# A change to a kernel

A Trainium2 kernel in raw Bass. Each change is traced through the code before it is run; then its result is given, and at the end why.

## The inputs

From the reference program:

~~~python
kernel_name = 'mk_xattn_seq_d1_seqx_r2_015b94'
~~~

The reference program's inputs, by name, type and shape:

~~~text
x: float32 [2, 2048, 640]
ctx_2048: float32 [2, 77, 1024]
L0_xattn_Wq: float32 [640, 640]
L0_xattn_Wk: float32 [640, 1024]
L0_xattn_Wv: float32 [640, 1024]
L0_xattn_Wk_ip: float32 [640, 1024]
L0_xattn_Wv_ip: float32 [640, 1024]
L0_xattn_Wo: float32 [640, 640]
L0_xattn_bo: float32 [640]
~~~

## The kernel

This version passes the check below. Parts that the changes do not touch are left out, as marked.

~~~python
import numpy as np
from contextlib import ExitStack
import concourse.bass as bass
from concourse import mybir
F32 = mybir.dt.float32
F32R = mybir.dt.float32r
F16 = mybir.dt.float16
ALU = mybir.AluOpType
ACT = mybir.ActivationFunctionType
AX_X = mybir.AxisListType.X
HEADS = 20
P = 128
TB = 512
def xattn_kernel(nc, x, ctx, wq, wk, wv, wo, bo, out):
    NB, _, G, _ = x.shape
    C = G * P
    HG = HEADS // G
    D = C // HEADS
    CC = ctx.shape[1]
    BL = ctx.shape[2]
    B = 2
    L = BL // B
    BPB = NB // B
    NU = NB * G
    TT = TB // P
    SCALE = float(D) ** -0.5
    TINY = 1e-30
    WARM_UP = 8
    RS = 3
    KR = 3 * D + 1
    def exists(t):
        return not isinstance(t, int) or 0 <= t < NB
    def shift(t, g, n):
        return t + (g + n) // G, (g + n) % G
    def nth(t, g):
        return t * G + g
    def slot_uses(t, g):
        return t * len(range(g % RS, G, RS)) + g // RS + 1
    def slot_before(t, g):
        back = next(n for n in range(1, 2 * G) if (g - n) % G % RS == g % RS)
        return shift(t, g, -back)
    def out_tiles(t, g):
        if isinstance(t, int):
            if (t, g) == (NB - 1, G - 2):
                return [(NB - 2, G - 3), (NB - 2, G - 2)]
            if (t, g) == (NB - 1, G - 1):
                return [(NB - 2, G - 1)]
            if t >= NB or (t, g) < (1, 1):
                return []
        return [(t - 1, g - 1) if g >= 1 else (t - 2, G - 1)]
    def filling(t, g):
        return isinstance(t, int) and t * G + g <= G
    def value_group(t, g):
        return (nth(t, g) + 1,) if isinstance(t, int) and -1 <= nth(t, g) < G - 1 else ()
    def query_group(t, g):
        return (nth(t, g) + 3,) if isinstance(t, int) and -2 <= nth(t, g) < G - 3 else ()
    def wo_chunks(t, g):
        return {0: (0, 1), G - 1: ()}.get(g, (g + 1,)) if isinstance(t, int) and t == 0 else ()
    def is_last(t):
        return isinstance(t, int) and t == NB - 1
    def x_split_at(t, g):
        if g != 3 or (isinstance(t, int) and not 1 <= t < NB - 1):
            return None
        return t + 1
    def attn_split_at(t, g):
        if isinstance(t, int) and (t, g) == (NB - 1, G - 1):
            return NB - 1, (0, 1, 2)
        if isinstance(t, int) and t == NB:
            return NB - 1, (3, 4) if g == 0 else ()
        return (t - 1, range(G)) if g == 0 and exists(t - 1) else (t, ())
    def run(engine, step, first, end):
        for g in (G - 2, G - 1):
            step(-1, g)
        for t in range(first):
            for g in range(G):
                step(t, g)
        with engine.Fori(first, end) as t:
            for g in range(G):
                step(t, g)
        for t in range(end, NB):
            for g in range(G):
                step(t, g)
        step(NB, 0)
    LOOP = (2, NB - 2)
    LOOP_PE = (BPB + 1, NB - 1)
    DVE_CHUNKS, POOL_CHUNKS = (1, 3), (0, 2, 4)
    DVE_HEADS, POOL_HEADS = (0,), (1, 2, 3)
    TOP_ACT, TOP_DVE = (0, 1, 2), (3,)
    with ExitStack() as stack:
        def sb(name, shape, dt, into=stack):
            return into.enter_context(nc.sbuf_tensor(name, shape, dt))
        def sem(name):
            return stack.enter_context(nc.semaphore(name))
        def sems(name, n):
            return [sem(f"{name}{i}") for i in range(n)]
# ... lines 96 to 107 left out
        v_scale = sb("v_scale", [P, G], F32)
        v_inv = sb("v_inv", [P, G], F32)
        bias = sb("bias", [P, G], F32)
        ident = sb("ident", [P, P], F32)
        ones = sb("ones", [L, D], F16)
        x_f = sb("x_f", [P, G, TB], F32)
        x_hi = sb("x_hi", [P, G, TB], F32R)
        x_lo = sb("x_lo", [P, G, TB], F32R)
# ... lines 116 to 122 left out
            k_hi = sb("k_hi", [P, G, BL], F32R, start_up)
            k_lo = sb("k_lo", [P, G, BL], F32R, start_up)
        p_f = sb("p_f", [L, HG, TB], F32)
        p_hi = sb("p_hi", [L, HG, TB], F16)
        p_lo = sb("p_lo", [L, HG, TB], F16)
        rden = sb("rden", [P, TB], F32)
        attn = sb("attn", [P, G, TB], F32)
        with ExitStack() as start_up:
            wv_sb = sb("wv_sb", [P, G, CC * P], F32, start_up)
            ctx_sb = sb("ctx_sb", [P, CC, BL], F32, start_up)
            vT = sb("vT", [P, BL], F32, start_up)
        attn_hi = sb("attn_hi", [P, G, TB], F32R)
        attn_lo = sb("attn_lo", [P, G, TB], F32R)
        x_res = sb("x_res", [P, RS, TB], F32)
        out_sb = sb("out_sb", [P, RS, TB], F32)
        def bank(name):
            return stack.enter_context(nc.psum_tensor(name, [P, 512], F32))
        ps_q, ps_o, ps_pv, ps_den = bank("ps_q"), bank("ps_o"), bank("ps_pv"), bank("ps_den")
# ... lines 141 to 145 left out
        ps_last = [ps_q, ps_m[0], ps_m[1], ps_o, ps_s[0]]
        def out_bank(t, k):
            if is_last(t):
                return ps_last[k]
            return ps_q if isinstance(t, int) and (t, k) == (NB - 2, G - 2) else ps_o
# ... lines 151 to 157 left out
        zero_done, const_done = sem("zero_done"), sem("const_done")
        kproj_done, khi_done, klo_done, diag_done = sem("kproj_done"), sem("khi_done"), sem("klo_done"), sem("diag_done")
# ... lines 160 to 165 left out
        PACK = 16 * (2 * HG + 1)
        ms_done, max_done, mT_done, mT_copied = sem("ms_done"), sem("max_done"), sem("mT_done"), sem("mT_copied")
        s_done, pf_done, phi_done = sem("s_done"), sem("pf_done"), sem("phi_done")
        plo_dve, plo_pool = sem("plo_dve"), sem("plo_pool")
        pv_done, rden_done, norm_done = sem("pv_done"), sem("rden_done"), sem("norm_done")
        ahi_done, alo_dve, alo_pool = sem("ahi_done"), sem("alo_dve"), sem("alo_pool")
        o_chunks, outs_done = sem("o_chunks"), sem("outs_done")
        res_in, out_in = sems("res_in", RS), sems("out_in", RS)
# ... lines 174 to 176 left out
        def _(sp):
            def load_x(t, chunks):
                for c in chunks:
                    if exists(t - 1):
                        sp.wait_ge(q_chunks, G * nth(t - 1, 0) + c + 1)
                    sp.dma_start(x_f[:, c, :], x[t, :, c, :]).then_inc(x_in[c], 16)
            for c in range(CC):
# ... lines 184 to 186 left out
            for g in range(G):
                sp.dma_start(wq_sb[:, g, :], wq[:, g, :]).then_inc(wq_in[g], 16)
                if g == 0:
                    load_x(0, range(G))
                    sp.dma_start(bias[:, :], bo).then_inc(bias_in, 16)
                sp.dma_start(wv_sb[:, g, :], wv[:, g, :]).then_inc(wv_in[g], 16)
            sp.wait_ge(klo_done, G)
            for i in range(HG):
                sp.dma_start(k_packed[2 * D:3 * D, :, i, :].bitcast(F32),
                             k_lo[D * i:D * (i + 1), :, :].bitcast(F32)).then_inc(kpack_in, 16)
            def load_max(t, g):
                sp.wait_ge(mT_copied, nth(t, g) + 1)
                sp.dma_start(q_packed[3 * D:KR, g % RS, :, :].bitcast(F32).rearrange("o i (a c) -> o (i a) c", c=P),
                             mxT[:, g % RS, :].bitcast(F32)).then_inc(pack_in[g % RS], 16)
            def pack_q(t, g):
                for row, src, done in ((2 * D, q_hi, qhi_done), (D, q_lo, qlo_done)):
                    sp.wait_ge(done, nth(t, g) + 1)
                    for i in range(HG):
                        sp.dma_start(q_packed[row:row + D, g % RS, i, :].bitcast(F32),
                                     src[D * i:D * (i + 1), g % RS, :].bitcast(F32)).then_inc(pack_in[g % RS], 16)
            def step(t, g):
                if exists(shift(t, g, 1)[0]):
                    load_max(*shift(t, g, 1))
                xt = t + 2 if g == G - 1 else t + 1
                if exists(xt) and not (isinstance(xt, int) and xt == 0):
                    early = isinstance(xt, int) and xt == 1
                    load_x(xt, ({G - 1: (0, 1), 0: (2, 3), 1: (4,)} if early else
                                {G - 1: (0,), 0: (1,), 1: (2,), 2: (3, 4)}).get(g, ()))
                for c in wo_chunks(t, g):
                    sp.dma_start(wo_sb[:, c, :], wo[:, c, :]).then_inc(wo_in[c], 16)
                if exists(shift(t, g, 2)[0]):
                    pack_q(*shift(t, g, 2))
            run(sp, step, *LOOP)
        @block.gpsimd
        def _(pool):
            nc.gpsimd.memset(k_diag[:, :, :, :].bitcast(F32), 0.0).then_inc(const_done, 1)
            pool.wait_ge(const_done, 1)
            nc.gpsimd.memset(k_packed[3 * D:KR, :, :, :].bitcast(F32), -1.0).then_inc(const_done, 1)
            pool.wait_ge(const_done, 2)
            nc.gpsimd.memset(ones[:, :], 1.0).then_inc(const_done, 1)
            pool.wait_ge(const_done, 3)
            nc.gpsimd.memset(ident[:, :], 0.0).then_inc(zero_done, 1)
            pool.wait_ge(zero_done, 1)
            nc.gpsimd.affine_select(out=ident[:, :], in_=ident[:, :], compare_op=ALU.not_equal, fill=1.0,
                                    base=0, pattern=[[-1, P]], channel_multiplier=1).then_inc(const_done, 1)
            def x_low(t, chunks):
                for c in chunks:
                    pool.wait_ge(xhi_done, G * t + c + 1)
                    nc.gpsimd.tensor_tensor(x_lo[:, c, :], x_f[:, c, :], x_hi[:, c, :].bitcast(F32),
                                            ALU.subtract).then_inc(xlo_pool, 1)
            def p_low(t, g, i):
                pool.wait_ge(phi_done, HG * nth(t, g) + i + 1)
                pool.wait_ge(pf_done, HG * nth(t, g) + i + 1)
                if exists(shift(t, g, -1)[0]):
                    pool.wait_ge(pv_done, nth(t, g))
                nc.gpsimd.tensor_tensor(p_lo[:, i, :], p_f[:, i, :], p_hi[:, i, :],
                                        ALU.subtract).then_inc(plo_pool, 1)
            def attn_low(t, chunks):
                for c in chunks:
                    pool.wait_ge(ahi_done, G * t + c + 1)
                    nc.gpsimd.tensor_tensor(attn_lo[:, c, :], attn[:, c, :], attn_hi[:, c, :].bitcast(F32),
                                            ALU.subtract).then_inc(alo_pool, 1)
            x_low(0, POOL_CHUNKS)
            for i in range(HG):
                pool.wait_ge(khi_done, G)
                if i >= 1:
                    pool.wait_ge(ktop_done, i)
                nc.gpsimd.tensor_copy(k_packed[0:D, :, i, :],
                                      k_hi[D * i:D * (i + 1), :, :].bitcast(F32)).then_inc(ktop_done, 1)
            def wo_low(c):
                pool.wait_ge(wo_hi_done, c + 1)
                nc.gpsimd.tensor_tensor(wo_lo[:, c, :], wo_sb[:, c, :], wo_hi[:, c, :].bitcast(F32),
                                        ALU.subtract).then_inc(wo_lo_done, 1)
            def step(t, g):
                xt, (at, chunks) = x_split_at(t, g), attn_split_at(t, g)
                mine = [c for c in POOL_CHUNKS if c in chunks]
                if xt is not None:
                    x_low(xt, POOL_CHUNKS[:2])
                if exists(t):
                    p_low(t, g, 1)
                if xt is not None:
                    x_low(xt, POOL_CHUNKS[2:])
                attn_low(at, mine[:1])
                if exists(t):
                    p_low(t, g, 2)
                    p_low(t, g, 3)
                attn_low(at, mine[1:])
                if isinstance(t, int) and (t, g) == (0, 2):
                    x_low(1, POOL_CHUNKS)
                for c in wo_chunks(*shift(t, g, -1)):
                    wo_low(c)
            run(pool, step, *LOOP)
        @block.scalar
        def _(act):
            def x_high(t, chunks):
                for c in chunks:
                    act.wait_ge(x_in[c], 16 * (t + 1))
                    if exists(t - 1):
                        act.wait_ge(q_chunks, G * nth(t - 1, G - 1) + c + 1)
                    nc.scalar.copy(x_hi[:, c, :], x_f[:, c, :]).then_inc(xhi_done, 1)
            def start_k():
                for g in range(G):
                    act.wait_ge(kproj_done, g + 1)
                    nc.scalar.copy(k_hi[:, g, :], ps_k[g][:, 0:BL]).then_inc(khi_done, 1)
            def diagonal_k(b, heads):
                act.wait_ge(const_done, 1)
                act.wait_ge(khi_done, G)
                for i in heads:
                    rows = slice(D * i, D * (i + 1))
                    nc.scalar.copy(k_diag[rows, :, b, L * i:L * (i + 1)],
                                   k_hi[rows, :, L * b:L * (b + 1)].bitcast(F32)).then_inc(diag_done, 1)
            def w_high(w_in, w_sb, w_hi, done, chunks):
                for c in chunks:
                    act.wait_ge(w_in[c], 16)
                    nc.scalar.copy(w_hi[:, c, :], w_sb[:, c, :]).then_inc(done, 1)
            def v_high(g):
                act.wait_ge(vtr_done, B * (g + 1))
                nc.scalar.copy(v_hi[:, :, P * g:P * (g + 1)],
                               ps_vt.rearrange("l (b c) -> l b c", b=B)).then_inc(vhi_done, 1)
            def q_high(t, g):
                act.wait_ge(q_chunks, G * (nth(t, g) + 1))
                if exists(slot_before(t, g)[0]):
                    act.wait_ge(s_done, HG * (nth(*slot_before(t, g)) + 1))
                nc.scalar.copy(q_hi[:, g % RS, :], ps_q[:, :]).then_inc(qhi_done, 1)
            def q_top(t, g):
                act.wait_ge(qhi_done, nth(t, g) + 1)
                for i in TOP_ACT:
                    nc.scalar.copy(q_packed[0:D, g % RS, i, :],
                                   q_hi[D * i:D * (i + 1), g % RS, :].bitcast(F32)).then_inc(qtop_act, 1)
            def attn_high(t, chunks):
                for c in chunks:
                    act.wait_ge(norm_done, G * t + c + 1)
                    if exists(t - 1):
                        act.wait_ge(o_chunks, G * nth(t - 1, G - 1) + c + 1)
                    nc.scalar.copy(attn_hi[:, c, :], attn[:, c, :]).then_inc(ahi_done, 1)
            def exponentials(t, g, i):
                act.wait_ge(s_done, HG * nth(t, g) + i + 1)
                if exists(shift(t, g, -1)[0]):
                    if i in DVE_HEADS:
                        act.wait_ge(plo_dve, len(DVE_HEADS) * (nth(t, g) - 1) + DVE_HEADS.index(i) + 1)
                    else:
                        act.wait_ge(plo_pool, len(POOL_HEADS) * (nth(t, g) - 1) + POOL_HEADS.index(i) + 1)
                nc.scalar.activation(p_f[:, i, :], ps_s[i % 2][0:L, :], ACT.Exp,
                                     scale=SCALE).then_inc(pf_done, 1)
                if exists(shift(t, g, -1)[0]):
                    act.wait_ge(pv_done, nth(t, g))
                nc.scalar.activation(p_hi[:, i, :], ps_s[i % 2][0:L, :], ACT.Exp,
                                     scale=SCALE).then_inc(phi_done, 1)
            def copy_max(t, g):
                act.wait_ge(mT_done, nth(t, g) + 1)
                if exists(slot_before(t, g)[0]):
                    act.wait_ge(s_done, HG * (nth(*slot_before(t, g)) + 1))
                nc.scalar.copy(mxT[:, g % RS, :], ps_mT).then_inc(mT_copied, 1)
            def load_residual(t, k):
                if is_last(t):
                    return
                if exists(slot_before(t, k)[0]):
                    act.wait_ge(outs_done, nth(*slot_before(t, k)) + 1)
                act.dma_start(x_res[:, k % RS, :], x[t, :, k, :]).then_inc(res_in[k % RS], 16)
            def store(t, k):
                act.wait_ge(outs_done, nth(t, k) + 1)
                if is_last(t):
                    act.dma_start(out[t, k], x_f[:, k, :]).then_inc(last_in, 16)
                    return
                act.dma_start(out[t, k], out_sb[:, k % RS, :]).then_inc(out_in[k % RS], 16)
            w_high(wq_in, wq_sb, wq_hi, wq_hi_done, (0,))
            x_high(0, range(G))
            start_k()
            diagonal_k(0, range(HG))
            def step(t, g):
                xt, (at, chunks) = x_split_at(t, g), attn_split_at(t, g)
                if xt is not None:
                    x_high(xt, range(0, 3))
                if exists(t):
                    exponentials(t, g, 0)
                    exponentials(t, g, 1)
                for tile in out_tiles(*shift(t, g, -1)):
                    store(*tile)
                if xt is not None:
                    x_high(xt, range(3, G))
                attn_high(at, [c for c in (0, 1) if c in chunks])
                if exists(t):
                    exponentials(t, g, 2)
                for v in value_group(t, g):
                    v_high(v)
                if exists(shift(t, g, 1)[0]):
                    copy_max(*shift(t, g, 1))
                if exists(t):
                    exponentials(t, g, 3)
                attn_high(at, [c for c in (2, 3) if c in chunks])
                if exists(shift(t, g, 1)[0]):
                    q_top(*shift(t, g, 1))
                for tile in out_tiles(*shift(t, g, 1)):
                    load_residual(*tile)
                attn_high(at, [c for c in (4,) if c in chunks])
                if exists(shift(t, g, 2)[0]):
                    q_high(*shift(t, g, 2))
                if isinstance(t, int) and (t, g) == (0, 2):
                    x_high(1, range(G))
                w_high(wq_in, wq_sb, wq_hi, wq_hi_done, query_group(t, g))
                if isinstance(t, int) and (t, g) == (-1, G - 2):
                    for i in range(HG):
                        nc.scalar.copy(k_packed[D:2 * D, :, i, :],
                                       k_hi[D * i:D * (i + 1), :, :].bitcast(F32)).then_inc(kmid_done, 1)
                if isinstance(t, int) and t == 0 and g <= 1:
                    diagonal_k(1, range(HG // 2 * g, HG // 2 * (g + 1)))
                w_high(wo_in, wo_sb, wo_hi, wo_hi_done, wo_chunks(*shift(t, g, -1)))
# ... lines 394 to 400 left out
        def _(dve):
            def start_k():
                for g in range(G):
                    dve.wait_ge(khi_done, g + 1)
                    nc.vector.tensor_tensor(k_lo[:, g, :], ps_k[g][:, 0:BL], k_hi[:, g, :].bitcast(F32),
                                            ALU.subtract).then_inc(klo_done, 1)
            def wq_low(chunks):
                for c in chunks:
                    dve.wait_ge(wq_hi_done, c + 1)
                    nc.vector.tensor_tensor(wq_lo[:, c, :], wq_sb[:, c, :],
                                            wq_hi[:, c, :].bitcast(F32), ALU.subtract).then_inc(wq_lo_done, 1)
            def scale_v(g):
                dve.wait_ge(vproj_done, g + 1)
                nc.vector.tensor_reduce(v_scale[:, g:g + 1], ps_v, AX_X, ALU.max,
                                        apply_absolute_value=True).then_inc(vscale_done, 1)
                dve.wait_ge(vscale_done, 3 * g + 1)
                nc.vector.tensor_scalar(v_scale[:, g:g + 1], v_scale[:, g:g + 1], TINY, None,
                                        ALU.max).then_inc(vscale_done, 1)
                dve.wait_ge(vscale_done, 3 * g + 2)
                nc.vector.reciprocal(v_inv[:, g:g + 1], v_scale[:, g:g + 1]).then_inc(vscale_done, 1)
                dve.wait_ge(vscale_done, 3 * g + 3)
                nc.vector.tensor_scalar(vT[:, :], ps_v, v_inv[:, g:g + 1], None, ALU.mult).then_inc(vT_done, 1)
            def v_low(g):
                dve.wait_ge(vhi_done, g + 1)
                nc.vector.tensor_tensor(v_lo[:, :, P * g:P * (g + 1)], ps_vt.rearrange("l (b c) -> l b c", b=B),
                                        v_hi[:, :, P * g:P * (g + 1)], ALU.subtract).then_inc(vlo_done, 1)
            def x_low(t, chunks):
                for c in chunks:
                    dve.wait_ge(xhi_done, G * t + c + 1)
                    nc.vector.tensor_tensor(x_lo[:, c, :], x_f[:, c, :], x_hi[:, c, :].bitcast(F32),
                                            ALU.subtract).then_inc(xlo_dve, 1)
            def q_low(t, g):
                dve.wait_ge(qhi_done, nth(t, g) + 1)
                nc.vector.tensor_tensor(q_lo[:, g % RS, :], ps_q[:, :], q_hi[:, g % RS, :].bitcast(F32),
                                        ALU.subtract).then_inc(qlo_done, 1)
            def q_top(t, g):
                dve.wait_ge(qhi_done, nth(t, g) + 1)
                for i in TOP_DVE:
                    nc.vector.tensor_copy(q_packed[0:D, g % RS, i, :],
                                          q_hi[D * i:D * (i + 1), g % RS, :].bitcast(F32)).then_inc(qtop_dve, 1)
            def reduce_max(t, g, tt):
                dve.wait_ge(ms_done, TT * nth(t, g) + tt + 1)
                if exists(slot_before(t, g)[0]):
                    dve.wait_ge(mT_done, nth(*slot_before(t, g)) + 1)
                nc.vector.tensor_reduce(mx[:, g % RS, :, tt],
                                        ps_m[tt % 2][:, 0:HG * L].rearrange("p (h k) -> p h k", k=L),
                                        AX_X, ALU.max).then_inc(max_done, 1)
            def p_low(t, g, i):
                dve.wait_ge(phi_done, HG * nth(t, g) + i + 1)
                dve.wait_ge(pf_done, HG * nth(t, g) + i + 1)
                nc.vector.tensor_tensor(p_lo[:, i, :], p_f[:, i, :], p_hi[:, i, :],
                                        ALU.subtract).then_inc(plo_dve, 1)
            def invert_den(t, g, half):
                cols = slice(TB // 2 * half, TB // 2 * (half + 1))
                dve.wait_ge(pv_done, nth(t, g) + 1)
                nc.vector.reciprocal(rden[:, cols], ps_den[:, cols]).then_inc(rden_done, 1)
            def normalise(t, g):
                dve.wait_ge(rden_done, 2 * (nth(t, g) + 1))
                if exists(t - 1):
                    if g in DVE_CHUNKS:
                        dve.wait_ge(alo_dve, len(DVE_CHUNKS) * (t - 1) + DVE_CHUNKS.index(g) + 1)
                    else:
                        dve.wait_ge(alo_pool, len(POOL_CHUNKS) * (t - 1) + POOL_CHUNKS.index(g) + 1)
                nc.vector.scalar_tensor_tensor(attn[:, g, :], ps_pv[:, :], v_scale[:, g:g + 1], rden[:, :],
                                               ALU.mult, ALU.mult).then_inc(norm_done, 1)
            def attn_low(t, c):
                dve.wait_ge(ahi_done, G * t + c + 1)
                nc.vector.tensor_tensor(attn_lo[:, c, :], attn[:, c, :], attn_hi[:, c, :].bitcast(F32),
                                        ALU.subtract).then_inc(alo_dve, 1)
            def finish_out(t, k):
                if is_last(t):
                    dve.wait_ge(last_done, k + 1)
                    nc.vector.scalar_tensor_tensor(x_f[:, k, :], out_bank(t, k)[:, :], bias[:, k:k + 1],
                                                   x_f[:, k, :], ALU.add, ALU.add).then_inc(outs_done, 1)
                    return
                dve.wait_ge(o_chunks, G * (nth(t, k) + 1))
                dve.wait_ge(res_in[k % RS], 16 * slot_uses(t, k))
                if exists(slot_before(t, k)[0]):
                    dve.wait_ge(out_in[k % RS], 16 * slot_uses(*slot_before(t, k)))
                nc.vector.scalar_tensor_tensor(out_sb[:, k % RS, :], out_bank(t, k)[:, :], bias[:, k:k + 1],
                                               x_res[:, k % RS, :], ALU.add, ALU.add).then_inc(outs_done, 1)
            nc.vector.memset(v_hi[:, 0, 0:TB], 1.0).then_inc(warm_ready, 1)
            wq_low((0,))
            x_low(0, DVE_CHUNKS)
            start_k()
            dve.wait_ge(bias_in, 16)
            def step(t, g):
                xt, (at, chunks) = x_split_at(t, g), attn_split_at(t, g)
                last_t, last_g = shift(t, g, -1)
                if isinstance(t, int) and t == NB:
                    attn_low(at, 3)
                if xt is not None:
                    x_low(xt, DVE_CHUNKS[:1])
                for v in value_group(t, g):
                    scale_v(v)
                if exists(shift(t, g, 1)[0]):
                    reduce_max(*shift(t, g, 1), 0)
                    reduce_max(*shift(t, g, 1), 1)
                if exists(t):
                    p_low(t, g, 0)
                if exists(shift(t, g, 1)[0]):
                    reduce_max(*shift(t, g, 1), 2)
                    reduce_max(*shift(t, g, 1), 3)
                if xt is not None:
                    x_low(xt, DVE_CHUNKS[1:])
                if exists(last_t):
                    invert_den(last_t, last_g, 0)
                for v in value_group(t, g):
                    v_low(v)
                if exists(last_t):
                    invert_den(last_t, last_g, 1)
                    normalise(last_t, last_g)
                if exists(shift(t, g, 1)[0]):
                    q_top(*shift(t, g, 1))
                for tile in out_tiles(t, g):
                    finish_out(*tile)
                if 1 in chunks:
                    attn_low(at, 1)
                if exists(shift(t, g, 2)[0]):
                    q_low(*shift(t, g, 2))
                if 1 in chunks and 3 in chunks:
                    attn_low(at, 3)
                wq_low(query_group(t, g))
                if isinstance(t, int) and (t, g) == (0, 2):
                    x_low(1, DVE_CHUNKS)
# ... lines 526 to 529 left out
        def _(pe):
            def warm_up():
                pe.wait_ge(warm_ready, 1)
                for _ in range(WARM_UP):
                    nc.tensor.matmul(ps_q[:, :], v_hi[:, 0, 0:P], v_hi[:, 0, 0:TB], start=True, stop=True)
            def start_k():
                for c in range(CC):
                    pe.wait_ge(ctx_in[c // 2], 16)
                    pe.wait_ge(wk_in[c], 16)
                    for g in range(G):
                        last = nc.tensor.matmul(ps_k[g][:, 0:BL], wk_sb[:, c, P * g:P * (g + 1)], ctx_sb[:, c, :],
                                                start=(c == 0), stop=(c == CC - 1))
                        if c == CC - 1:
                            last.then_inc(kproj_done, 1)
            def project_v(g):
# ... lines 545 to 549 left out
                for c in range(CC):
                    last = nc.tensor.matmul(ps_v, wv_sb[:, g, P * c:P * (c + 1)], ctx_sb[:, c, :],
                                            start=(c == 0), stop=(c == CC - 1))
                last.then_inc(vproj_done, 1)
            def transpose_v(g):
                pe.wait_ge(const_done, 4)
                pe.wait_ge(vT_done, g + 1)
                for b in range(B):
                    nc.tensor.transpose(ps_vt[:, P * b:P * (b + 1)], vT[:, L * b:L * (b + 1)],
                                        ident[:, :]).then_inc(vtr_done, 1)
# ... lines 560 to 566 left out
            def wait_chunk(hi, lo_dve, lo_pool, t, c):
                pe.wait_ge(hi, G * t + c + 1)
                if c in DVE_CHUNKS:
                    pe.wait_ge(lo_dve, len(DVE_CHUNKS) * t + DVE_CHUNKS.index(c) + 1)
                else:
                    pe.wait_ge(lo_pool, len(POOL_CHUNKS) * t + POOL_CHUNKS.index(c) + 1)
            def project_q(t, g, chunks):
                def ready(c):
                    if isinstance(t, int) and t == 0 and c == 0:
                        pe.wait_ge(wq_hi_done, g + 1)
                        pe.wait_ge(wq_lo_done, g + 1)
                    if g == 0:
                        wait_chunk(xhi_done, xlo_dve, xlo_pool, t, c)
# ... lines 580 to 582 left out
            def max_scores(t, g, tt, b):
                if tt == 0:
                    pe.wait_ge(qhi_done, nth(t, g) + 1)
                if tt >= 2:
                    pe.wait_ge(max_done, TT * nth(t, g) + tt - 1)
                elif exists(shift(t, g, -1)[0]):
                    pe.wait_ge(max_done, TT * (nth(t, g) - 1) + tt + 3)
                    pe.wait_ge(mT_copied, nth(t, g))
                nc.tensor.matmul(ps_m[tt % 2][:, 0:HG * L], q_hi[:, g % RS, P * tt:P * (tt + 1)],
                                 k_diag[:, g, b, :], start=True, stop=True).then_inc(ms_done, 1)
            def transpose_max(t, g):
                pe.wait_ge(max_done, TT * (nth(t, g) + 1))
                nc.tensor.transpose(ps_mT, mx[:, g % RS, :, :].rearrange("p i t -> p (i t)"),
                                    ident[:, :]).then_inc(mT_done, 1)
            def scores(t, g, i, b):
# ... lines 598 to 603 left out
                nc.tensor.matmul(ps_s[i % 2][0:L, :], k_packed[0:KR, g, i, L * b:L * (b + 1)],
                                 q_packed[0:KR, g % RS, i, :], start=True, stop=True).then_inc(s_done, 1)
            def values(t, g, b):
                def attend(v, p, **flags):
                    for i in range(HG):
                        nc.tensor.matmul(ps_pv[D * i:D * (i + 1), :], v[:, b, P * g + D * i:P * g + D * (i + 1)],
                                         p[:, i, :], tile_position=(0, D * i), **flags)
                def add_up(p, **flags):
                    for i in range(HG):
                        last = nc.tensor.matmul(ps_den[D * i:D * (i + 1), :], ones[:, :], p[:, i, :],
                                                tile_position=(0, D * i), **flags)
                    return last
                pe.wait_ge(phi_done, HG * (nth(t, g) + 1))
                if exists(shift(t, g, -1)[0]):
                    pe.wait_ge(norm_done, nth(t, g))
                attend(v_hi, p_hi, start=True, stop=False)
                attend(v_lo, p_hi, start=False, stop=False)
                add_up(p_hi, start=True, stop=False)
                pe.wait_ge(plo_dve, len(DVE_HEADS) * (nth(t, g) + 1))
                pe.wait_ge(plo_pool, len(POOL_HEADS) * (nth(t, g) + 1))
                attend(v_hi, p_lo, start=False, stop=True)
                add_up(p_lo, start=False, stop=True).then_inc(pv_done, 1)
            def project_out(t, k, chunks):
                def ready(c):
                    if k == 0:
                        wait_chunk(ahi_done, alo_dve, alo_pool, t, c)
                if chunks[0] == 0 and out_bank(t, k) is ps_q:
                    pe.wait_ge(qlo_done, NU)
                elif chunks[0] == 0 and exists(shift(t, k, -1)[0]):
                    pe.wait_ge(outs_done, nth(t, k))
                project(out_bank(t, k), wo_hi, wo_lo, attn_hi, attn_lo, k, chunks, ready, o_chunks)
            def last_tiles(c):
# ... lines 636 to 653 left out
            def batch(t):
                return t // BPB if isinstance(t, int) else B - 1
            def fill(t, g):
# ... lines 657 to 662 left out
                if (t, g) == (-1, G - 1):
                    pe.wait_ge(diag_done, HG)
                    pe.wait_ge(klo_done, G)
                for v in value_group(t, g):
# ... lines 667 to 669 left out
                    max_scores(max_t, max_g, 1, batch(max_t))
                if (t, g) == (0, 0):
                    pe.wait_ge(kpack_in, 16 * HG)
                    pe.wait_ge(kmid_done, HG)
                    pe.wait_ge(ktop_done, HG)
                if exists(t):
                    scores(t, g, 0, batch(t))
# ... lines 677 to 696 left out
            def step(t, g):
                max_t, max_g = shift(t, g, 1)
                last_t, last_g = shift(t, g, -1)
                tiles = out_tiles(t, g)
                if filling(t, g):
                    fill(t, g)
                    return
                if isinstance(t, int) and (t, g) == (1, 1):
                    pe.wait_ge(wo_hi_done, G)
                    pe.wait_ge(wo_lo_done, G)
                    pe.wait_ge(diag_done, HG * B)
                values(last_t, last_g, batch(last_t))
                if exists(t):
                    scores(t, g, 0, batch(t))
                    scores(t, g, 1, batch(t))
                if exists(max_t):
                    max_scores(max_t, max_g, 0, batch(max_t))
                    max_scores(max_t, max_g, 1, batch(max_t))
                if tiles:
                    project_out(*tiles[0], (0, 1))
                if exists(max_t):
                    max_scores(max_t, max_g, 2, batch(max_t))
                    max_scores(max_t, max_g, 3, batch(max_t))
                if exists(t):
                    scores(t, g, 2, batch(t))
                if tiles:
                    project_out(*tiles[0], (2, 3))
                if exists(t):
                    scores(t, g, 3, batch(t))
                if exists(max_t):
                    transpose_max(max_t, max_g)
                if tiles:
                    project_out(*tiles[0], (4,))
                if exists(shift(t, g, 2)[0]):
                    project_q(*shift(t, g, 2), range(G))
                for tile in tiles[1:]:
                    project_out(*tile, range(G))
                if isinstance(t, int) and (t, g) == (NB - 1, G - 1):
                    last_tiles(0)
                if isinstance(t, int) and t == NB:
                    for c in range(1, G):
                        last_tiles(c)
            run(pe, step, *LOOP_PE)
def kernel(x, ctx_2048, L0_xattn_Wq, L0_xattn_Wk, L0_xattn_Wv, L0_xattn_Wk_ip, L0_xattn_Wv_ip, L0_xattn_Wo,
# ... lines 741 to 743 left out
    Bn, S, C = x.shape
    _, L, CC = ctx_2048.shape
    G = C // P
    NB = Bn * S // TB
    def w_layout(w):
        w = np.asarray(w)
        return np.ascontiguousarray(w.reshape(w.shape[0], -1, P).transpose(2, 1, 0))
    def by_group(w):
        w = w_layout(w)
        return np.ascontiguousarray(w.reshape(P, -1, G, P).transpose(0, 2, 1, 3).reshape(P, G, -1))
# ... lines 754 to 763 left out
    aps = [nc.dram_tensor(f"in_{n}", a.shape, mybir.dt.from_np(a.dtype), kind="ExternalInput").ap()
           for n, a in arrays.items()]
    out = nc.dram_tensor("out", (NB, G, P, TB), F32, kind="ExternalOutput").ap()
# ... lines 767 to 771 left out
~~~

## The check

Each version is built for the chip and then run in the instruction-level simulator with its race detector on. The run must end, and the outputs must be finite and agree with the reference within bounds. A version can fail by a data race, a semaphore race, a deadlock, NaN or inf, wrong values, a read of memory that it has not written, or a refusal by the build. The simulator fills memory that was never written with NaN and refuses most reads of bytes that still belong to an earlier tile.

## Change 1, to the kernel above

~~~diff
--- before.py
+++ after.py
@@ -28,6 +28,7 @@
     WARM_UP = 8
     RS = 3
     KR = 3 * D + 1
+    DS = 8
     def exists(t):
         return not isinstance(t, int) or 0 <= t < NB
     def shift(t, g, n):
@@ -56,18 +57,24 @@
         return (nth(t, g) + 3,) if isinstance(t, int) and -2 <= nth(t, g) < G - 3 else ()
     def wo_chunks(t, g):
         return {0: (0, 1), G - 1: ()}.get(g, (g + 1,)) if isinstance(t, int) and t == 0 else ()
+    def rows_of(g):
+        return [n for n in range(DS) if n % G == g]
     def is_last(t):
         return isinstance(t, int) and t == NB - 1
     def x_split_at(t, g):
         if g != 3 or (isinstance(t, int) and not 1 <= t < NB - 1):
             return None
         return t + 1
-    def attn_split_at(t, g):
+    def last_split_at(t, g):
         if isinstance(t, int) and (t, g) == (NB - 1, G - 1):
-            return NB - 1, (0, 1, 2)
-        if isinstance(t, int) and t == NB:
-            return NB - 1, (3, 4) if g == 0 else ()
-        return (t - 1, range(G)) if g == 0 and exists(t - 1) else (t, ())
+            return (0, 1, 2)
+        return (3, 4) if isinstance(t, int) and t == NB else ()
+    def ends(t, g):
+        return g == 0 and exists(t) and exists(t - 1)
+    def ended(t, g):
+        return g == 1 and ends(t, 0)
+    def inverts(t, g):
+        return is_last(t) or (g == G - 1 and exists(t))
     def run(engine, step, first, end):
         for g in (G - 2, G - 1):
             step(-1, g)
@@ -109,7 +116,7 @@
         v_inv = sb("v_inv", [P, G], F32)
         bias = sb("bias", [P, G], F32)
         ident = sb("ident", [P, P], F32)
-        ones = sb("ones", [L, D], F16)
+        ones = sb("ones", [L, G + 1, D], F16)
         x_f = sb("x_f", [P, G, TB], F32)
         x_hi = sb("x_hi", [P, G, TB], F32R)
         x_lo = sb("x_lo", [P, G, TB], F32R)
@@ -125,7 +132,7 @@
         p_f = sb("p_f", [L, HG, TB], F32)
         p_hi = sb("p_hi", [L, HG, TB], F16)
         p_lo = sb("p_lo", [L, HG, TB], F16)
-        rden = sb("rden", [P, TB], F32)
+        rden_rows = sb("rden_rows", [P, TB], F32)
         attn = sb("attn", [P, G, TB], F32)
         with ExitStack() as start_up:
             wv_sb = sb("wv_sb", [P, G, CC * P], F32, start_up)
@@ -134,7 +141,7 @@
         attn_hi = sb("attn_hi", [P, G, TB], F32R)
         attn_lo = sb("attn_lo", [P, G, TB], F32R)
         x_res = sb("x_res", [P, RS, TB], F32)
-        out_sb = sb("out_sb", [P, RS, TB], F32)
+        rden = sb("rden", [P, RS, TB], F32)
         def bank(name):
             return stack.enter_context(nc.psum_tensor(name, [P, 512], F32))
         ps_q, ps_o, ps_pv, ps_den = bank("ps_q"), bank("ps_o"), bank("ps_pv"), bank("ps_den")
@@ -167,7 +174,9 @@
         ms_done, max_done, mT_done, mT_copied = sem("ms_done"), sem("max_done"), sem("mT_done"), sem("mT_copied")
         s_done, pf_done, phi_done = sem("s_done"), sem("pf_done"), sem("phi_done")
         plo_dve, plo_pool = sem("plo_dve"), sem("plo_pool")
-        pv_done, rden_done, norm_done = sem("pv_done"), sem("rden_done"), sem("norm_done")
+        ones_done = sem("ones_done")
+        pv_done, pv_copied, rden_done, norm_done = sem("pv_done"), sem("pv_copied"), sem("rden_done"), sem("norm_done")
+        rden_in = sems("rden_in", RS)
         ahi_done, alo_dve, alo_pool = sem("ahi_done"), sem("alo_dve"), sem("alo_pool")
         o_chunks, outs_done = sem("o_chunks"), sem("outs_done")
         res_in, out_in = sems("res_in", RS), sems("out_in", RS)
@@ -198,6 +207,13 @@
                 sp.wait_ge(mT_copied, nth(t, g) + 1)
                 sp.dma_start(q_packed[3 * D:KR, g % RS, :, :].bitcast(F32).rearrange("o i (a c) -> o (i a) c", c=P),
                              mxT[:, g % RS, :].bitcast(F32)).then_inc(pack_in[g % RS], 16)
+            def spread_rden(t):
+                sp.wait_ge(rden_done, 2 * (t + 1))
+                for c in range(G):
+                    if exists(slot_before(t, c)[0]):
+                        sp.wait_ge(norm_done, nth(*slot_before(t, c)) + 1)
+                    rows = rden_rows[c:P:DS, :].unsqueeze(1).to_broadcast([P // DS, DS, TB])
+                    sp.dma_start(rden[:, c % RS, :], rows).then_inc(rden_in[c % RS], 16)
             def pack_q(t, g):
                 for row, src, done in ((2 * D, q_hi, qhi_done), (D, q_lo, qlo_done)):
                     sp.wait_ge(done, nth(t, g) + 1)
@@ -207,6 +223,8 @@
             def step(t, g):
                 if exists(shift(t, g, 1)[0]):
                     load_max(*shift(t, g, 1))
+                if ends(t, g):
+                    spread_rden(t - 1)
                 xt = t + 2 if g == G - 1 else t + 1
                 if exists(xt) and not (isinstance(xt, int) and xt == 0):
                     early = isinstance(xt, int) and xt == 1
@@ -223,8 +241,13 @@
             pool.wait_ge(const_done, 1)
             nc.gpsimd.memset(k_packed[3 * D:KR, :, :, :].bitcast(F32), -1.0).then_inc(const_done, 1)
             pool.wait_ge(const_done, 2)
-            nc.gpsimd.memset(ones[:, :], 1.0).then_inc(const_done, 1)
-            pool.wait_ge(const_done, 3)
+            nc.gpsimd.memset(ones[:, 0:G, :], 0.0).then_inc(ones_done, 1)
+            pool.wait_ge(ones_done, 1)
+            nc.gpsimd.memset(ones[:, G, :], 1.0).then_inc(ones_done, 1)
+            for n in range(DS):
+                pool.wait_ge(ones_done, n + 2)
+                nc.gpsimd.memset(ones[:, n % G, n:D:DS], 1.0).then_inc(ones_done, 1)
+            pool.wait_ge(ones_done, DS + 2)
             nc.gpsimd.memset(ident[:, :], 0.0).then_inc(zero_done, 1)
             pool.wait_ge(zero_done, 1)
             nc.gpsimd.affine_select(out=ident[:, :], in_=ident[:, :], compare_op=ALU.not_equal, fill=1.0,
@@ -258,19 +281,23 @@
                 nc.gpsimd.tensor_tensor(wo_lo[:, c, :], wo_sb[:, c, :], wo_hi[:, c, :].bitcast(F32),
                                         ALU.subtract).then_inc(wo_lo_done, 1)
             def step(t, g):
-                xt, (at, chunks) = x_split_at(t, g), attn_split_at(t, g)
-                mine = [c for c in POOL_CHUNKS if c in chunks]
+                xt = x_split_at(t, g)
+                mine = [c for c in POOL_CHUNKS if c in last_split_at(t, g)]
+                if ended(t, g):
+                    attn_low(t - 1, POOL_CHUNKS[1:])
                 if xt is not None:
                     x_low(xt, POOL_CHUNKS[:2])
                 if exists(t):
                     p_low(t, g, 1)
                 if xt is not None:
                     x_low(xt, POOL_CHUNKS[2:])
-                attn_low(at, mine[:1])
+                attn_low(NB - 1, mine[:1])
                 if exists(t):
                     p_low(t, g, 2)
                     p_low(t, g, 3)
-                attn_low(at, mine[1:])
+                attn_low(NB - 1, mine[1:])
+                if ends(t, g):
+                    attn_low(t - 1, POOL_CHUNKS[:1])
                 if isinstance(t, int) and (t, g) == (0, 2):
                     x_low(1, POOL_CHUNKS)
                 for c in wo_chunks(*shift(t, g, -1)):
@@ -341,30 +368,35 @@
                 if is_last(t):
                     return
                 if exists(slot_before(t, k)[0]):
-                    act.wait_ge(outs_done, nth(*slot_before(t, k)) + 1)
+                    act.wait_ge(out_in[k % RS], 16 * slot_uses(*slot_before(t, k)))
                 act.dma_start(x_res[:, k % RS, :], x[t, :, k, :]).then_inc(res_in[k % RS], 16)
             def store(t, k):
                 act.wait_ge(outs_done, nth(t, k) + 1)
                 if is_last(t):
                     act.dma_start(out[t, k], x_f[:, k, :]).then_inc(last_in, 16)
                     return
-                act.dma_start(out[t, k], out_sb[:, k % RS, :]).then_inc(out_in[k % RS], 16)
+                act.dma_start(out[t, k], x_res[:, k % RS, :]).then_inc(out_in[k % RS], 16)
             w_high(wq_in, wq_sb, wq_hi, wq_hi_done, (0,))
             x_high(0, range(G))
             start_k()
             diagonal_k(0, range(HG))
             def step(t, g):
-                xt, (at, chunks) = x_split_at(t, g), attn_split_at(t, g)
+                xt, chunks = x_split_at(t, g), last_split_at(t, g)
                 if xt is not None:
                     x_high(xt, range(0, 3))
                 if exists(t):
                     exponentials(t, g, 0)
+                if ended(t, g):
+                    attn_high(t - 1, (3,))
+                if exists(t):
                     exponentials(t, g, 1)
+                if ended(t, g):
+                    attn_high(t - 1, (4,))
                 for tile in out_tiles(*shift(t, g, -1)):
                     store(*tile)
                 if xt is not None:
                     x_high(xt, range(3, G))
-                attn_high(at, [c for c in (0, 1) if c in chunks])
+                attn_high(NB - 1, [c for c in (0, 1) if c in chunks])
                 if exists(t):
                     exponentials(t, g, 2)
                 for v in value_group(t, g):
@@ -373,14 +405,18 @@
                     copy_max(*shift(t, g, 1))
                 if exists(t):
                     exponentials(t, g, 3)
-                attn_high(at, [c for c in (2, 3) if c in chunks])
+                attn_high(NB - 1, [c for c in (2, 3) if c in chunks])
                 if exists(shift(t, g, 1)[0]):
                     q_top(*shift(t, g, 1))
                 for tile in out_tiles(*shift(t, g, 1)):
                     load_residual(*tile)
-                attn_high(at, [c for c in (4,) if c in chunks])
+                attn_high(NB - 1, [c for c in (4,) if c in chunks])
+                if ends(t, g):
+                    attn_high(t - 1, (0,))
                 if exists(shift(t, g, 2)[0]):
                     q_high(*shift(t, g, 2))
+                if ends(t, g):
+                    attn_high(t - 1, (1, 2))
                 if isinstance(t, int) and (t, g) == (0, 2):
                     x_high(1, range(G))
                 w_high(wq_in, wq_sb, wq_hi, wq_hi_done, query_group(t, g))
@@ -453,16 +489,30 @@
             def invert_den(t, g, half):
                 cols = slice(TB // 2 * half, TB // 2 * (half + 1))
                 dve.wait_ge(pv_done, nth(t, g) + 1)
-                nc.vector.reciprocal(rden[:, cols], ps_den[:, cols]).then_inc(rden_done, 1)
-            def normalise(t, g):
-                dve.wait_ge(rden_done, 2 * (nth(t, g) + 1))
+                nc.vector.reciprocal(rden_rows[:, cols], ps_den[:, cols]).then_inc(rden_done, 1)
+            def free_chunk(t, g):
                 if exists(t - 1):
                     if g in DVE_CHUNKS:
                         dve.wait_ge(alo_dve, len(DVE_CHUNKS) * (t - 1) + DVE_CHUNKS.index(g) + 1)
                     else:
                         dve.wait_ge(alo_pool, len(POOL_CHUNKS) * (t - 1) + POOL_CHUNKS.index(g) + 1)
-                nc.vector.scalar_tensor_tensor(attn[:, g, :], ps_pv[:, :], v_scale[:, g:g + 1], rden[:, :],
-                                               ALU.mult, ALU.mult).then_inc(norm_done, 1)
+            def copy_values(t, g):
+                dve.wait_ge(pv_done, nth(t, g) + 1)
+                free_chunk(t, g)
+                if isinstance(t, int) and (t, g) == (0, 1):
+                    dve.wait_ge(diag_done, HG * B)
+                nc.vector.tensor_scalar(attn[:, g, :], ps_pv[:, :], v_scale[:, g:g + 1], None,
+                                        ALU.mult).then_inc(pv_copied, 1)
+            def normalise(t, g):
+                if is_last(t):
+                    free_chunk(t, g)
+                    dve.wait_ge(rden_done, 2 * (NB - 1) + 2 * (g + 1))
+                    nc.vector.scalar_tensor_tensor(attn[:, g, :], ps_pv[:, :], v_scale[:, g:g + 1], rden_rows[:, :],
+                                                   ALU.mult, ALU.mult).then_inc(norm_done, 1)
+                    return
+                dve.wait_ge(pv_copied, G * t + g + 1)
+                dve.wait_ge(rden_in[g % RS], 16 * slot_uses(t, g))
+                nc.vector.tensor_tensor(attn[:, g, :], attn[:, g, :], rden[:, g % RS, :], ALU.mult).then_inc(norm_done, 1)
             def attn_low(t, c):
                 dve.wait_ge(ahi_done, G * t + c + 1)
                 nc.vector.tensor_tensor(attn_lo[:, c, :], attn[:, c, :], attn_hi[:, c, :].bitcast(F32),
@@ -475,9 +525,7 @@
                     return
                 dve.wait_ge(o_chunks, G * (nth(t, k) + 1))
                 dve.wait_ge(res_in[k % RS], 16 * slot_uses(t, k))
-                if exists(slot_before(t, k)[0]):
-                    dve.wait_ge(out_in[k % RS], 16 * slot_uses(*slot_before(t, k)))
-                nc.vector.scalar_tensor_tensor(out_sb[:, k % RS, :], out_bank(t, k)[:, :], bias[:, k:k + 1],
+                nc.vector.scalar_tensor_tensor(x_res[:, k % RS, :], out_bank(t, k)[:, :], bias[:, k:k + 1],
                                                x_res[:, k % RS, :], ALU.add, ALU.add).then_inc(outs_done, 1)
             nc.vector.memset(v_hi[:, 0, 0:TB], 1.0).then_inc(warm_ready, 1)
             wq_low((0,))
@@ -485,17 +533,25 @@
             start_k()
             dve.wait_ge(bias_in, 16)
             def step(t, g):
-                xt, (at, chunks) = x_split_at(t, g), attn_split_at(t, g)
+                xt, chunks = x_split_at(t, g), last_split_at(t, g)
                 last_t, last_g = shift(t, g, -1)
                 if isinstance(t, int) and t == NB:
-                    attn_low(at, 3)
+                    attn_low(NB - 1, 3)
                 if xt is not None:
                     x_low(xt, DVE_CHUNKS[:1])
                 for v in value_group(t, g):
                     scale_v(v)
+                if exists(last_t) and not is_last(last_t):
+                    copy_values(last_t, last_g)
                 if exists(shift(t, g, 1)[0]):
                     reduce_max(*shift(t, g, 1), 0)
                     reduce_max(*shift(t, g, 1), 1)
+                if ended(t, g):
+                    normalise(t - 1, 4)
+                    attn_low(t - 1, 3)
+                    q_low(*shift(t, 0, 2))
+                if inverts(last_t, last_g):
+                    invert_den(last_t, last_g, 0)
                 if exists(t):
                     p_low(t, g, 0)
                 if exists(shift(t, g, 1)[0]):
@@ -503,23 +559,24 @@
                     reduce_max(*shift(t, g, 1), 3)
                 if xt is not None:
                     x_low(xt, DVE_CHUNKS[1:])
-                if exists(last_t):
-                    invert_den(last_t, last_g, 0)
                 for v in value_group(t, g):
                     v_low(v)
-                if exists(last_t):
+                if inverts(last_t, last_g):
                     invert_den(last_t, last_g, 1)
+                if is_last(last_t):
                     normalise(last_t, last_g)
                 if exists(shift(t, g, 1)[0]):
                     q_top(*shift(t, g, 1))
                 for tile in out_tiles(t, g):
                     finish_out(*tile)
                 if 1 in chunks:
-                    attn_low(at, 1)
-                if exists(shift(t, g, 2)[0]):
+                    attn_low(NB - 1, 1)
+                if ends(t, g):
+                    for c in range(4):
+                        normalise(t - 1, c)
+                    attn_low(t - 1, 1)
+                elif exists(shift(t, g, 2)[0]):
                     q_low(*shift(t, g, 2))
-                if 1 in chunks and 3 in chunks:
-                    attn_low(at, 3)
                 wq_low(query_group(t, g))
                 if isinstance(t, int) and (t, g) == (0, 2):
                     x_low(1, DVE_CHUNKS)
@@ -552,7 +609,7 @@
                                             start=(c == 0), stop=(c == CC - 1))
                 last.then_inc(vproj_done, 1)
             def transpose_v(g):
-                pe.wait_ge(const_done, 4)
+                pe.wait_ge(const_done, 3)
                 pe.wait_ge(vT_done, g + 1)
                 for b in range(B):
                     nc.tensor.transpose(ps_vt[:, P * b:P * (b + 1)], vT[:, L * b:L * (b + 1)],
@@ -610,19 +667,24 @@
                                          p[:, i, :], tile_position=(0, D * i), **flags)
                 def add_up(p, **flags):
                     for i in range(HG):
-                        last = nc.tensor.matmul(ps_den[D * i:D * (i + 1), :], ones[:, :], p[:, i, :],
-                                                tile_position=(0, D * i), **flags)
+                        last = nc.tensor.matmul(ps_den[D * i:D * (i + 1), :], ones[:, G if is_last(t) else g, :],
+                                                p[:, i, :], tile_position=(0, D * i), **flags)
                     return last
+                first, end = (True, True) if is_last(t) else (g == 0, g == G - 1)
                 pe.wait_ge(phi_done, HG * (nth(t, g) + 1))
-                if exists(shift(t, g, -1)[0]):
+                if is_last(t) and g >= 1:
                     pe.wait_ge(norm_done, nth(t, g))
+                elif exists(shift(t, g, -1)[0]):
+                    pe.wait_ge(pv_copied, nth(t, g))
+                    if g == 0:
+                        pe.wait_ge(rden_done, 2 * t)
                 attend(v_hi, p_hi, start=True, stop=False)
                 attend(v_lo, p_hi, start=False, stop=False)
-                add_up(p_hi, start=True, stop=False)
+                add_up(p_hi, start=first, stop=False)
                 pe.wait_ge(plo_dve, len(DVE_HEADS) * (nth(t, g) + 1))
                 pe.wait_ge(plo_pool, len(POOL_HEADS) * (nth(t, g) + 1))
                 attend(v_hi, p_lo, start=False, stop=True)
-                add_up(p_lo, start=False, stop=True).then_inc(pv_done, 1)
+                add_up(p_lo, start=False, stop=end).then_inc(pv_done, 1)
             def project_out(t, k, chunks):
                 def ready(c):
                     if k == 0:
@@ -670,6 +732,7 @@
                     max_scores(max_t, max_g, 1, batch(max_t))
                 if (t, g) == (0, 0):
                     pe.wait_ge(kpack_in, 16 * HG)
+                    pe.wait_ge(ones_done, DS + 2)
                     pe.wait_ge(kmid_done, HG)
                     pe.wait_ge(ktop_done, HG)
                 if exists(t):
~~~

### Trace

1. Hunks in order.
   - `DS = 8` and `rows_of` are new; `rows_of` is never called in the printed lines.
   - `attn_split_at` becomes `last_split_at`, `ends`, `ended` and `inverts`.
   - `ones` becomes [L, G+1, D]. `rden` is renamed `rden_rows`. `out_sb` goes, and a three-slot `rden` takes its place.
   - `ones_done`, `pv_copied` and `rden_in[3]` are new semaphores.
   - SP gains `spread_rden`. Pool fills `ones` by ten memsets and moves `attn_low`. ACT moves `attn_high`, and residual and store now share `x_res`.
   - DVE gains `copy_values` and in-place `normalise`, `invert_den` runs once per t, and one `q_low` moves.
   - PE accumulates `ps_den` over five groups. `const_done` is waited at 3 and `ones_done` at 10.

2. Sizes. `q_packed[0:D]`, 20 heads, G groups and `POOL_CHUNKS` up to 4 give G = 5, HG = 4, D = 128/4 = 32. `ones` grows by 5·32·2 = 320 bytes. The other buffers swap for equal sizes.

3. Is every row of `ps_den` given a denominator? `ones[:, n % G, n:D:DS]` sets columns n, n+8, n+16, n+24 for n = 0..7. Group 0 owns residues 0 and 5, group 1 owns 1 and 6, group 2 owns 2 and 7, and groups 3 and 4 own one each. All 32 columns of a head are covered exactly once, so no reciprocal of zero arises. The last t uses `ones[:, G, :]`, all ones.

4. Does the accumulation survive? `start=first` is true only at g = 0, once per head, each in its own 32-partition quadrant. The Trainium skill, on PSUM, says first_mm clears a bank × written quadrants. `attend(start=True)` is in another bank. Groups 1..4 add zeros to foreign rows. Could another tensor alias `ps_den` during t = 0? `ps_v` and `ps_vt` are defined in left-out lines, so this stays open.

5. Spread DMA. Source `rden_rows[c:P:DS]` has 16 rows, each repeated 8 times; destination row 8j+k receives row c+8j. The heads are (8j+k)//32 = j//4 and (c+8j)//32 = j//4, equal. Partition stepping is in dim 0 and the step-0 dim is on the source. The DMA page of the Trainium skill lets a source repeat and forbids partition steps only in later dims; the destination stays [128, 512]. Shapes [16,8,512] and [128,512] hold equal counts, and `load_max` already pairs [1,16,128] with [16,128].

6. `rden` slots. Chunks 0 and 3 share slot 0, and 1 and 4 share slot 1. c = 3 waits `norm_done` of (t,0); c = 4 waits that of (t,1). DVE normalises 0, 1, 2, 3 at step (t+1,0), and c = 2 is issued before the wait for c = 3, so there is no cycle. The `rden_in[0]` target for (0,3) is 16·2 = 32, and the previous 16 was consumed before the second DMA. The counts close.

7. `rden_rows` overwritten while DMAs read it? A middle trip inverts (t,4) at step (t+1,0), after `normalise(t-1, 4)` at (t,1) and all others of t-1 have waited on every spread. The last trip inverts (NB-1,0) at step (NB-1,1), and the `ended` block with `normalise(t - 1, 4)` stands before it. `ps_den` itself is protected by `pe.wait_ge(rden_done, 2 * t)`. For the last t, g ≥ 1 waits `norm_done`, and that normalise waited for both halves: 2(NB-1)+2(g+1).

8. `ps_pv` and `attn`. `values(t,g)` waits `pv_copied` nth(t,g). The copies stop at G(NB-1), which is what (NB-1,0) asks. `copy_values` calls `free_chunk`, and alo of t-1 implies ahi of t-1 and the multiply before it. In-place `normalise` waits `pv_copied`, then `rden_in`. `tensor_scalar` has one PSUM input, and `tensor_tensor` has two SBUF inputs at partition 0: both legal.

9. Start-up aliases. `attn` lies over a released region, perhaps `k_hi`, which `diagonal_k(1, ...)` still reads. `copy_values(0,1)` waits `diag_done` 8. `copy_values(0,0)` does not. Does slice 0 overlap? In the old code `normalise(0,0)` wrote all 128 partitions of slice 0 at DVE step (0,1), with nothing ordering it after ACT's heads 2 and 3 at the end of ACT step (0,1): `p_low(0,1,0)` and `v_high(2)` both precede that. The checked version would have raced, so slice 0 does not overlap. The new `rden` may lie over `wv_sb`; its first write follows `rden_done` 2, after `pv_done` 5, and PE has projected all v by step (0,3).

10. `x_res` reuse. Tile m is finished at step m+6, stored at m+7 and loaded at m+5. Slot predecessor m-2 is stored at m+5, earlier in the same ACT step than `load_residual`, which waits `out_in`. At the tail, (NB-2,3) loads at (NB-1,2), where (NB-2,0) is stored first; (NB-2,4) loads at (NB-1,3) after the store of (NB-2,1). `finish_out` reads and writes the same slice elementwise after `res_in`. No deadlock and no race.

11. Cycle at step (t,1)? DVE does `copy_values(t,0)`, `reduce_max(t,2,0..1)`, `normalise(t-1,4)`, `attn_low(t-1,3)`, `q_low(t,2)`. Ahi 4 comes from ACT after `exponentials(t,1,0)`, which needs q_packed (t,1), packed at (t-1,4) with its max at SP step (t,0). SP stands in `pack_q(t,2)` on `qlo_done` after issuing the spread, and nothing DVE needs lies behind it. Pool's `attn_low` of 2 and 4 needs ACT after `exponentials(t,1,1)`, whose pool inputs are of (t,0). PE's `project_out(0,1)` needs alo of chunks 0 and 1, both placed at the end of step (t,0). It closes.

12. Steady PE order: `values(last)` comes first in the step, so `copy_values` before `reduce_max` is safe. In `fill` the place of `values` is left out. Were it behind `max_scores(.., 2)`, which waits for `reduce_max(.., 0)`, DVE and PE would block each other. The old order only forced it before `scores(.., 2)`, through the p_hi wait on `pv_done`. This stays unsettled.

13. Constants. `ones_done` is 1+1+8 = 10 = DS+2, waited before (0,0). `const_done` is now k_diag, k_packed, ident = 3, matching `transpose_v`. Each memset waits for its predecessor.

14. Loop and tail. In `Fori`, `is_last` is False and `ends` is true at g = 0; `q_low(t,2)` runs once, by `ended` instead of the `elif`. Chunk orders 0..4 for ahi, 0,2,4 for pool and 1,3 for DVE match the counts. `last_split_at` keeps the old tail.

15. Weighing: no printed line gives a fault. The riskiest new access is the last t's `invert_den` over `rden_rows` beside the spread DMAs, closed by `dve.wait_ge(rden_in[g % RS], 16 * slot_uses(t, g))` in the `ended` block. The residue is `fill` order (deadlock) and a hidden `ps_den` alias. A pass is forecast.

Verdict before the run: it passes the check (chance of passing: 77 in 100).

### Result

The version passed the check. It also gave the right result on a Trainium2 chip.

## Why change 1 passed

A near version failed with a data race:

~~~text
RaceCondition: Single-core race (core 0)
WRITE(attn) without proper synchronization with prior op READ(k_hi) which is Activation instruction #61, but this WRITE is only synchronized with Activation instructions through #60.
Prior Instruction I-1153 : ACT TensorCopy wait:S[khi_done]>=5 out=[dt.float32r@k_diag_set+197582:[[3080, 32], [616, 5], [1, 77]]] in=[dt.float32@k_hi_set+49357:[[770, 32], [154, 5], [1, 77]]]  update:S[diag_done]++1
[cut]
~~~

From that version to this one:

~~~diff
--- before.py
+++ after.py
@@ -500,4 +500,6 @@
                 dve.wait_ge(pv_done, nth(t, g) + 1)
                 free_chunk(t, g)
+                if isinstance(t, int) and (t, g) == (0, 1):
+                    dve.wait_ge(diag_done, HG * B)
                 nc.vector.tensor_scalar(attn[:, g, :], ps_pv[:, :], v_scale[:, g:g + 1], None,
                                         ALU.mult).then_inc(pv_copied, 1)
@@ -547,4 +549,5 @@
                 if ended(t, g):
                     normalise(t - 1, 4)
+                    attn_low(t - 1, 3)
                     q_low(*shift(t, 0, 2))
                 if inverts(last_t, last_g):
@@ -569,6 +572,4 @@
                 if 1 in chunks:
                     attn_low(NB - 1, 1)
-                if ended(t, g):
-                    attn_low(t - 1, 3)
                 if ends(t, g):
                     for c in range(4):
~~~

The easiest place to break was the start-up memory under `attn`. `diagonal_k(1, ...)` still reads `k_hi` on ACT at the end of step (0,1). The near version's message names a WRITE(attn) against that READ(k_hi): partition 64 with b = 1, so head 2, ACT instruction #61, while the write was ordered only through #60. The write is likely `copy_values(0, 1)`, since the added lines guard only that call.

In the kernel before the change `normalise(0, 1)` followed `p_low(0, 2, 0)`, whose `phi_done` wait covers ACT work issued after the diagonal copies. The change moves the `attn` write ahead of `p_low`. `dve.wait_ge(diag_done, HG * B)`, which is 4·2 = 8, restores the order. The rule, from the message, is that a write over reused bytes must be ordered after their last reader.

The line that moved matters too. In the near version `attn_low(t - 1, 3)` came after `finish_out(*tile)` at (t,1). That tile is (t-1,0), and its `o_chunks` wait needs PE's chunk 3, which `wait_chunk` holds for `alo_dve`. By the printed lines that is likely a deadlock (not run on its own; `project` is left out). Placed before `finish_out`, chunk 3 is ready.

The trace in hindsight. Step 9 decided it: it found the `k_hi` alias and the wait for 8, though not the `p_low` order that used to protect the write. Step 11 listed `attn_low(t-1,3)` but never tested it against `finish_out` of the same step, the second place that had to hold.

Step 10 is false in "Slot predecessor m-2". That holds for k = 0 and 1; for k = 3 and 4 it is m-3, and for k = 2 it is m-5. m-2 is the tightest case, so the finding stands. Step 1's "`invert_den` runs once per t" and step 4's "true only at g = 0" are false for the last t, where `invert_den` runs for every group and `first` is True at every g; step 7 counts those inversions correctly, and neither slip changes a finding.

The result settles the doubts of steps 4 and 12, the `ps_den` alias and the order in `fill`, for this build. Both rested on left-out lines. Step 9's claim that slice 0 is clear of `k_hi` was instead inferred from the printed order of the checked version, and the pass agrees with it.

To carry over. When a write into a buffer laid over released start-up memory moves earlier on its engine, list the waits it used to stand behind and find the one that covered the old tensor's last reader. When a producer moves within a step, check that no wait ahead of it on the same engine depends on its result.
